# A change to a kernel

A Trainium2 kernel in Tile for eight cores. Each change is traced through the code before it is run; then its result is given, and at the end why.

## The reference

~~~python
import numpy as np
import jax
import jax.numpy as jnp
def _softmax(x, axis=-1):
    return jax.nn.softmax(x, axis=axis)
def _gelu(x):
    return jax.nn.gelu(x, approximate=True)
def _silu(x):
    return jax.nn.silu(x)
def _sigmoid(x):
    return jax.nn.sigmoid(x)
def _layernorm(x, axis=-1, eps=1e-05):
    m = jnp.mean(x, axis=axis, keepdims=True)
    v = jnp.var(x, axis=axis, keepdims=True)
    return (x - m) / jnp.sqrt(v + eps)
def _scatter_add(tgt, idx, src, axis=0):
    return tgt.at[idx].add(src)
def _segment_sum(src, seg, n):
    return jax.ops.segment_sum(src, seg, n)
kernel_name = 'mk_adaln_d1_jaxref_r8_c58ec4'
def setup_float32(seed: int=0):
    np.random.seed(seed)
    _w = jnp.asarray
    def _L0_attn_setup():
        import jax, jax.numpy as jnp
        import numpy as np
        N_HEADS = 16
        HIDDEN = 128
        HEAD_DIM = 64
        BSZ = 4
        SEQ = 128
        SCALE = HEAD_DIM ** (-0.5)
        key = jax.random.key(0)
        k_x, k_q, k_k, k_v, k_o = jax.random.split(key, 5)
        s = HIDDEN ** (-0.5)
        return {'x': jax.random.normal(k_x, (BSZ, SEQ, HIDDEN), dtype=jnp.float32), 'wq': jax.random.normal(k_q, (N_HEADS * HEAD_DIM, HIDDEN), dtype=jnp.float32) * s, 'wk': jax.random.normal(k_k, (N_HEADS * HEAD_DIM, HIDDEN), dtype=jnp.float32) * s, 'wv': jax.random.normal(k_v, (N_HEADS * HEAD_DIM, HIDDEN), dtype=jnp.float32) * s, 'wo': jax.random.normal(k_o, (HIDDEN, N_HEADS * HEAD_DIM), dtype=jnp.float32) * s}
    _L0_attn_in = _L0_attn_setup()
    def _L0_ffn_setup():
        import jax, jax.numpy as jnp
        import numpy as np
        B, T, C = (2, 128, 128)
        H = 512
        E_R, E_S, K = (8, 2, 2)
        def _rmsnorm(x, g):
            eps = jnp.finfo(x.dtype).eps
            return x * jax.lax.rsqrt(jnp.mean(x * x, axis=-1, keepdims=True) + eps) * g
        def _experts_mlp(x, g, W1, b1, W2, b2):
            xn = _rmsnorm(x, g)
            h = jnp.einsum('btc,ech->bteh', xn, W1) + b1
            h = jax.nn.gelu(h, approximate=False)
            return jnp.einsum('bteh,ehc->btec', h, W2) + b2
        key = jax.random.key(0)
        ks = jax.random.split(key, 12)
        s = 0.02
        return {'u': jax.random.normal(ks[0], (B, T, C), dtype=jnp.float32), 'g_shared': jnp.ones((C,), jnp.float32), 'W1_s': jax.random.normal(ks[1], (E_S, C, H), jnp.float32) * s, 'b1_s': jax.random.normal(ks[2], (E_S, H), jnp.float32) * s, 'W2_s': jax.random.normal(ks[3], (E_S, H, C), jnp.float32) * s, 'b2_s': jax.random.normal(ks[4], (E_S, C), jnp.float32) * s, 'g_routed': jnp.ones((C,), jnp.float32), 'W1_r': jax.random.normal(ks[5], (E_R, C, H), jnp.float32) * s, 'b1_r': jax.random.normal(ks[6], (E_R, H), jnp.float32) * s, 'W2_r': jax.random.normal(ks[7], (E_R, H, C), jnp.float32) * s, 'b2_r': jax.random.normal(ks[8], (E_R, C), jnp.float32) * s, 'centroids': jax.random.normal(ks[9], (C, E_R), jnp.float32) * s}
    _L0_ffn_in = _L0_ffn_setup()
    _L0_c = _w((lambda *s: np.random.randn(*s).astype(np.float32) * 0.05)(8, 128))
    _L0_wmod = _w((lambda *s: np.random.randn(*s).astype(np.float32) * 0.05)(128, 6 * 128) * 128 ** (-0.5))
    _d = {'L0_attn_x': _L0_attn_in['x'], 'L0_attn_wq': _L0_attn_in['wq'], 'L0_attn_wk': _L0_attn_in['wk'], 'L0_attn_wv': _L0_attn_in['wv'], 'L0_attn_wo': _L0_attn_in['wo'], 'L0_ffn_g_shared': _L0_ffn_in['g_shared'], 'L0_ffn_W1_s': _L0_ffn_in['W1_s'], 'L0_ffn_b1_s': _L0_ffn_in['b1_s'], 'L0_ffn_W2_s': _L0_ffn_in['W2_s'], 'L0_ffn_b2_s': _L0_ffn_in['b2_s'], 'L0_ffn_g_routed': _L0_ffn_in['g_routed'], 'L0_ffn_W1_r': _L0_ffn_in['W1_r'], 'L0_ffn_b1_r': _L0_ffn_in['b1_r'], 'L0_ffn_W2_r': _L0_ffn_in['W2_r'], 'L0_ffn_b2_r': _L0_ffn_in['b2_r'], 'L0_ffn_centroids': _L0_ffn_in['centroids'], 'L0_c': _L0_c, 'L0_wmod': _L0_wmod}
    _x0 = _d['L0_attn_x']
    _d['L0_attn_x'] = jax.random.normal(jax.random.fold_in(jax.random.key(0), 1), (8, 512, 128), dtype=_x0.dtype)
    del _x0
    return _d
def reference_float32(L0_attn_x, L0_attn_wq, L0_attn_wk, L0_attn_wv, L0_attn_wo, L0_ffn_g_shared, L0_ffn_W1_s, L0_ffn_b1_s, L0_ffn_W2_s, L0_ffn_b2_s, L0_ffn_g_routed, L0_ffn_W1_r, L0_ffn_b1_r, L0_ffn_W2_r, L0_ffn_b2_r, L0_ffn_centroids, L0_c, L0_wmod):
    def _L0_attn_ref(x, wq, wk, wv, wo):
        import jax, jax.numpy as jnp
        import numpy as np
        N_HEADS = 16
        HIDDEN = 128
        HEAD_DIM = 64
        BSZ = 4
        SEQ = 128
        SCALE = HEAD_DIM ** (-0.5)
        bsz, seqlen, _ = x.shape
        xq = jnp.einsum('bsh,oh->bso', x, wq)
        xk = jnp.einsum('bsh,oh->bso', x, wk)
        xv = jnp.einsum('bsh,oh->bso', x, wv)
        xq = xq.reshape(bsz, N_HEADS, seqlen, HEAD_DIM)
        xk = xk.reshape(bsz, N_HEADS, seqlen, HEAD_DIM)
        xv = xv.reshape(bsz, N_HEADS, seqlen, HEAD_DIM)
        scores = jnp.einsum('bhid,bhjd->bhij', xq, xk) * SCALE
        scores = jax.nn.softmax(scores, axis=-1)
        out = jnp.einsum('bhij,bhjd->bhid', scores, xv)
        out = out.reshape(bsz, seqlen, N_HEADS * HEAD_DIM)
        return jnp.einsum('bso,ho->bsh', out, wo)
    def _L0_ffn_ref(u, g_shared, W1_s, b1_s, W2_s, b2_s, g_routed, W1_r, b1_r, W2_r, b2_r, centroids):
        import jax, jax.numpy as jnp
        import numpy as np
        B, T, C = (2, 128, 128)
        H = 512
        E_R, E_S, K = (8, 2, 2)
        def _rmsnorm(x, g):
            eps = jnp.finfo(x.dtype).eps
            return x * jax.lax.rsqrt(jnp.mean(x * x, axis=-1, keepdims=True) + eps) * g
        def _experts_mlp(x, g, W1, b1, W2, b2):
            xn = _rmsnorm(x, g)
            h = jnp.einsum('btc,ech->bteh', xn, W1) + b1
            h = jax.nn.gelu(h, approximate=False)
            return jnp.einsum('bteh,ehc->btec', h, W2) + b2
        h_s = _experts_mlp(u, g_shared, W1_s, b1_s, W2_s, b2_s).sum(axis=-2)
        scores = jax.nn.sigmoid(u @ centroids)
        gpk, i_topk = jax.lax.top_k(scores, K)
        gk = gpk / scores.sum(axis=-1, keepdims=True)
        routed_all = _experts_mlp(u, g_routed, W1_r, b1_r, W2_r, b2_r)
        routed_topk = jnp.take_along_axis(routed_all, i_topk[..., None], axis=2)
        h_r = (gk[..., None] * routed_topk).sum(axis=-2)
        return u + h_s + h_r
    x = L0_attn_x
    mod = (_silu(L0_c) @ L0_wmod).reshape(L0_c.shape[0], 6, 1, -1)
    sa, ca, ga, sb, cb, gb = (mod[:, 0], mod[:, 1], mod[:, 2], mod[:, 3], mod[:, 4], mod[:, 5])
    ga = (2 * (ga >= 0) - 1) * jnp.maximum(jnp.abs(ga), 0.25)
    gb = (2 * (gb >= 0) - 1) * jnp.maximum(jnp.abs(gb), 0.25)
    h = _layernorm(x, axis=-1) * (1 + ca) + sa
    x = x + ga * _L0_attn_ref(h, L0_attn_wq, L0_attn_wk, L0_attn_wv, L0_attn_wo)
    h = _layernorm(x, axis=-1) * (1 + cb) + sb
    x = x + gb * _L0_ffn_ref(h, L0_ffn_g_shared, L0_ffn_W1_s, L0_ffn_b1_s, L0_ffn_W2_s, L0_ffn_b2_s, L0_ffn_g_routed, L0_ffn_W1_r, L0_ffn_b1_r, L0_ffn_W2_r, L0_ffn_b2_r, L0_ffn_centroids)
    return x
_drawn_inputs = setup_float32
def setup_float32(seed=0):
    import zlib
    import numpy as np
    out = dict(_drawn_inputs(seed))
    spreads = {'L0_ffn_g_shared': (1.0, 0.6), 'L0_ffn_g_routed': (1.0, 0.6)}
    factors = {'L0_ffn_W1_s': 2.922,
     'L0_ffn_b1_s': 8.0,
     'L0_ffn_W2_s': 2.837,
     'L0_ffn_b2_s': 8.0,
     'L0_ffn_W1_r': 8.0,
     'L0_ffn_b1_r': 8.0,
     'L0_ffn_W2_r': 8.0,
     'L0_ffn_b2_r': 44.843,
     'L0_ffn_centroids': 8.0}
    for name, (base, spread) in spreads.items():
        noise = np.random.default_rng([zlib.crc32(name.encode()), seed]).standard_normal(out[name].shape)
        drawn = base * np.exp(spread * noise) if base else spread * noise
        out[name] = jnp.asarray(drawn.astype(out[name].dtype))
    for name, factor in factors.items():
        out[name] = (out[name] * factor).astype(out[name].dtype)
    return out
def setup_inputs():
    return {k: jnp.asarray(v).astype(jnp.bfloat16) for k, v in setup_float32(0).items()}
def reference(**inputs):
    out = reference_float32(**{k: v.astype(jnp.float32) for k, v in inputs.items()})
    return jax.tree.map(lambda v: v.astype(jnp.bfloat16), out)
~~~

## The kernel

This version passes the check below.

~~~python
from contextlib import ExitStack
from concourse import mybir, bass
import concourse.tile as tile
from concourse.masks import make_identity
AF = mybir.ActivationFunctionType
ALU = mybir.AluOpType
BF = mybir.dt.bfloat16
F32 = mybir.dt.float32
ET = mybir.EngineType
SHIFT = -40.0
PSUM = bass.MemoryType.PSUM
def input_shard_spec():
    b = ("core_a", "core_b", "hbm")
    return {"L0_attn_x": (b, None, None), "L0_c": (b, None)}
def bc(ap, shape):
    return ap.broadcast_to(shape)
def kernel(tc, ins, outs):
    nc = tc.nc
    out = outs[0]
    V, A, G, T = nc.vector, nc.scalar, nc.gpsimd, nc.tensor
    with ExitStack() as es:
        cp = es.enter_context(tc.tile_pool(name="const", bufs=1))
        wp = es.enter_context(tc.tile_pool(name="work", bufs=2))
        es.enter_context(tc.manual_schedule(engines={ET.PE, ET.Activation, ET.DVE, ET.Pool}))
        xin = ins["L0_attn_x"]
        X0 = cp.tile([128, 128], BF, name="X0")
        X1 = cp.tile([128, 3, 128], BF, name="X1")
        col = cp.tile([128, 3], BF, name="col")
        W3 = [cp.tile([128, 8, 128], BF, name=f"W{i}") for i in range(3)]
        wmA = cp.tile([128, 256], BF, name="wmA")
        wmB = cp.tile([128, 512], BF, name="wmB")
        wo = cp.tile([128, 1024], BF, name="wo")
        b1t = cp.tile([10, 512], BF, name="b1t")
        b2 = cp.tile([10, 128], BF, name="b2")
        cen = cp.tile([128, 8], BF, name="cen")
        W1 = cp.tile([128, 10, 512], BF, name="W1")
        W2 = cp.tile([128, 10, 4, 128], BF, name="W2")
        def xg(g):
            return X0[:] if g == 0 else X1[:, g - 1, :]
        def qkv(i, k):
            return dict(out=W3[i][:], in_=ins[k].rearrange("(b p) c -> p b c" if i == 2 else "(p b) c -> p b c", b=8))
        nc.sync.dma_start(out=X0[:], in_=xin[0].rearrange("(h q p) c -> q h p c", h=2, q=4)[0])
        nc.scalar.dma_start(out=col[:, 0:1], in_=ins["L0_c"].rearrange("a c -> c a"))
        G.dma_start(out=wmA[:], in_=ins["L0_wmod"][:, 0:256])
        nc.sync.dma_start(**qkv(0, "L0_attn_wq"))
        nc.sync.dma_start(**qkv(1, "L0_attn_wk"))
        nc.sync.dma_start(**qkv(2, "L0_attn_wv"))
        for hf in range(2):
            nc.sync.dma_start(out=X1[64 * hf:64 * hf + 64], in_=xin[0, 256 * hf + 64:256 * hf + 256, :].rearrange("(g p) c -> p g c", p=64))
        nc.sync.dma_start(out=wmB[:], in_=ins["L0_wmod"][:, 256:768])
        nc.sync.dma_start(out=wo[:], in_=ins["L0_attn_wo"][:, :])
        nc.sync.dma_start(out=col[:, 1:2], in_=ins["L0_ffn_g_shared"][:].rearrange("(c a) -> c a", a=1))
        nc.sync.dma_start(out=col[:, 2:3], in_=ins["L0_ffn_g_routed"][:].rearrange("(c a) -> c a", a=1))
        nc.sync.dma_start(out=cen[:], in_=ins["L0_ffn_centroids"][:, :])
        nc.sync.dma_start(out=b1t[0:2, :], in_=ins["L0_ffn_b1_s"][:, :])
        nc.sync.dma_start(out=b1t[2:10, :], in_=ins["L0_ffn_b1_r"][:, :])
        nc.sync.dma_start(out=W1[:, 0:2], in_=ins["L0_ffn_W1_s"].rearrange("e c h -> c e h"))
        nc.sync.dma_start(out=W1[:, 2:10], in_=ins["L0_ffn_W1_r"].rearrange("e c h -> c e h"))
        nc.sync.dma_start(out=W2[:, 0:2], in_=ins["L0_ffn_W2_s"].rearrange("e (p k) c -> p e k c", k=4))
        nc.sync.dma_start(out=W2[:, 2:10], in_=ins["L0_ffn_W2_r"].rearrange("e (p k) c -> p e k c", k=4))
        nc.sync.dma_start(out=b2[0:8, :], in_=ins["L0_ffn_b2_r"][:, :])
        nc.sync.dma_start(out=b2[8:10, :], in_=ins["L0_ffn_b2_s"][:, :])
        A.preload_act_table_set("natural_log_exp_and_others")
        warm = cp.tile([128, 512], BF, name="warm")
        V.memset(warm[:], 0.0)
        idf = cp.tile([128, 128], F32, name="idf")
        make_identity(nc, idf[:])
        idb = cp.tile([128, 128], BF, name="idb")
        G.tensor_copy(idb[:], idf[:])
        mhalf = cp.tile([128, 3, 1], F32, name="mhalf")
        G.memset(mhalf[:], -0.5)
        ebase = cp.tile([128, 8], F32, name="ebase")
        G.memset(ebase[:], 2.718281828459045)
        hT, QT, KT, VA, OT = [], [], [], [], []
        for g in range(4):
            hT.append(cp.tile([128, 128], BF, name=f"hT{g}"))
            QT.append(cp.tile([128, 2, 16, 32], BF, name=f"QT{g}"))
            KT.append(cp.tile([128, 2, 16, 32], BF, name=f"KT{g}"))
            VA.append(cp.tile([128, 2, 2, 4, 65], BF, name=f"VA{g}"))
            OT.append(cp.tile([128, 8, 128], BF, name=f"OT{g}"))
            G.memset(VA[g][:, :, :, :, 64:65], 1.0)
        WT = [cp.tile([128, 1024], BF, name=f"WT{i}") for i in range(3)]
        WoT = cp.tile([128, 8, 128], BF, name="WoT")
        mrow = cp.tile([128, 4, 128], F32, name="mrow")
        gbb = cp.tile([128, 128], BF, name="gbb")
        saca = cp.tile([128, 2], F32, name="saca")
        b1T = cp.tile([128, 4, 10], F32, name="b1T")
        cenf = cp.tile([128, 8], F32, name="cenf")
        Rall = cp.tile([128, 8, 2, 4, 1], F32, name="Rall")
        xT = cp.tile([128, 512], BF, name="xT")
        lg = cp.tile([128, 4, 8], F32, name="lg")
        pw = cp.tile([128, 4, 8], F32, name="pw")
        bounce = nc.dram_tensor("bounce", [512, 128], F32)
        base4 = cp.tile([128, 4, 128], F32, name="base4")
        psI = tc.tile_pool(name="psI", bufs=1, space=PSUM)
        pi_ = psI.__enter__()
        bk = [pi_.tile([128, 512], F32, name=f"bk{i}") for i in range(8)]
        def mt(shape, dt, name):
            return pm_.tile(shape, dt, tag="m", name=name)
        def small(name, n=1):
            return wp.tile([128, n], F32, tag=name, name=name)
        def rstd_pool(var, eps, tag):
            e, r = small(tag + "e"), small(tag + "r")
            G.tensor_scalar(e[:], var, eps, None, op0=ALU.add)
            G.tensor_tensor(r[:], e[:], mhalf[:, 0], op=ALU.pow)
            return r
        def rstd_act(var, eps, tag):
            e, r = small(tag + "e"), small(tag + "r")
            A.activation(e[:], var, AF.Ln, bias=eps)
            A.activation(r[:], e[:], AF.Exp, scale=-0.5)
            return r
        def stats(x, mv):
            st = small("bs6", 6)
            V.bn_stats(st[:], x)
            V.bn_aggr(mv, st[:])
        def ln1_t(g, xn):
            pt = mt([128, 128], BF, "pt")
            T.transpose(pt[:], xn[:], idb[:])
            return pt
        def ln1_b(g, pt):
            V.tensor_scalar(hT[g][:], pt[:], saca[:, 1:2], saca[:, 0:1], op0=ALU.mult, op1=ALU.add)
        def wtr(i, pa, pb):
            for b in range(8):
                T.transpose((pa if b < 5 else pb)[:, 128 * (b % 5):128 * (b % 5) + 128], W3[i][:, b, :], idb[:])
        def wev(i, pa, pb):
            for cp_, p, lo, n in ((V.tensor_copy, pa, 0, 5), (A.copy, pb, 5, 3)):
                cp_(WT[i][:].rearrange("h (c b q) -> h b c q", b=8, c=16)[:, lo:lo + n], p[:, 0:128 * n].rearrange("h (b c q) -> h b c q", b=n, c=16))
        def qkm(g, i, half, pq):
            for c in range(8):
                pos = 4 * (c % 2) + c // 2
                for hf in range(2):
                    T.matmul(pq[64 * hf:64 * hf + 64, 64 * pos:64 * pos + 64], lhsT=WT[i][:, 64 * (8 * half + c):64 * (8 * half + c) + 64],
                             rhs=hT[g][:, 64 * hf:64 * hf + 64], start=True, stop=True)
        def qkc(g, i, half, pq, copy, pp=slice(0, 2), lo=0, hi=8):
            copy((QT, KT)[i][g][:, pp, 8 * half + lo:8 * half + hi, :], pq[:].rearrange("p (c q t) -> p q c t", c=8, q=2)[:, pp, lo:hi, :])
        def qk(g, i, half, copy):
            pq = mt([128, 512], F32, "pq")
            qkm(g, i, half, pq)
            qkc(g, i, half, pq, copy)
        def vproj(g, hf, copy):
            wv = WT[2][:].rearrange("p (i j r) -> p i j r", i=2, j=4)
            pv = mt([128, 512], F32, "pv")
            for pp in range(2):
                for j in range(4):
                    T.matmul(pv[32 * j:32 * j + 32, 256 * pp:256 * pp + 256], lhsT=hT[g][:, 64 * hf + 32 * pp:64 * hf + 32 * pp + 32],
                             rhs=wv[:, :, j, :], start=True, stop=True, tile_position=(0, 32 * j))
            copy(VA[g][:, hf, :, :, 0:64], pv[:].rearrange("p (a b d) -> p a b d", a=2, b=4))
        St, Pt, Ot = {}, {}, {}
        def S_(n):
            q, jb = n // 4, n % 4
            g, pp = q // 2, q % 2
            S = St[n] = ps_.tile([128, 2, 512], F32, tag="s", name="S")
            for hd in range(2):
                T.matmul(S[:, hd, :], lhsT=KT[g][64 * hd:64 * hd + 64, pp, 4 * jb:4 * jb + 4, :],
                         rhs=QT[g][64 * hd:64 * hd + 64, pp, :, :], start=True, stop=True)
        def E_(n):
            P = Pt[n] = wp.tile([128, 2, 512], BF, tag="P", name="P", bufs=6)
            A.activation(P[:], St.pop(n)[:], AF.Exp, scale=0.125, bias=SHIFT)
        def AV_(n):
            q, jb = n // 4, n % 4
            g, pp = q // 2, q % 2
            if jb == 0:
                Ot[q] = po_.tile([128, 2, 512], F32, tag="o", name="O")
            P = Pt.pop(n)
            O = Ot[q][:, :, 0:260].rearrange("p h (b d) -> p h b d", b=4)
            for hd in range(2):
                for ib in range(4):
                    T.matmul(O[:, hd, ib, :], lhsT=P[:, hd, 128 * ib:128 * ib + 128], rhs=VA[g][:, hd, pp, jb, :],
                             start=(jb == 0 and ib == 0), stop=(jb == 3 and ib == 3), skip_group_check=True)
            if jb == 3:
                norm(q)
        Ons = {}
        def norm(q):
            O = Ot.pop(q)[:, :, 0:260].rearrange("p h (b d) -> p h b d", b=4)
            V.reciprocal(Rall[:, q], O[:, :, :, 64:65])
            On = Ons[q] = wp.tile([128, 2, 4, 64], BF, tag="On", name="On", bufs=4)
            V.tensor_mul(On[:], O[:, :, :, 0:64], bc(Rall[:, q], [128, 2, 4, 64]))
        def otr(q):
            g, pp = q // 2, q % 2
            pT = mt([128, 2, 2, 128], BF, "pT")
            for hd in range(2):
                for i2 in range(2):
                    T.transpose(pT[:, hd, i2, :], Ons[q][:, hd, 2 * i2:2 * i2 + 2, :], idb[:])
            dst = OT[g][:].rearrange("p k (h q t) -> p h k q t", h=2, q=2)[:, :, :, pp, :]
            V.tensor_copy(dst, pT[:].rearrange("p h i (c t) -> p h (i c) t", c=4))
        st = [dict() for _ in range(4)]
        def post1(g):
            py = st[g]["py"] = mt([128, 128], F32, "py")
            T.matmul(py[:], lhsT=idb[:], rhs=xg(g), start=True, stop=False)
            for k in range(8):
                T.matmul(py[:], lhsT=OT[g][:, k, :], rhs=WoT[:, k, :], start=False, stop=(k == 7))
        def post2(g):
            py = st[g]["py"]
            mv = small("mv", 2)
            stats(py[:], mv[:])
            x1 = st[g]["x1"] = wp.tile([128, 128], F32, tag="x1", name="x1")
            V.tensor_copy(x1[:], py[:])
            r = rstd_pool(mv[:, 1:2], 1e-5, "b")
            u = st[g]["u"] = wp.tile([128, 128], F32, tag="u", name="u")
            G.tensor_scalar(u[:], x1[:], mv[:, 0:1], r[:], op0=ALU.subtract, op1=ALU.mult)
            G.tensor_mul(u[:], u[:], mrow[:, 2, :])
            G.tensor_add(u[:], u[:], mrow[:, 1, :])
        def msq(u):
            junk = wp.tile([128, 128], F32, tag="junk", name="junk")
            ms = small("ms")
            V.tensor_tensor_reduce(junk[:], u[:], u[:], 1.0 / 128, 0.0, op0=ALU.mult, op1=ALU.add, accum_out=ms[:])
            return ms
        def post3(g):
            u = st[g]["u"]
            r2 = rstd_pool(msq(u)[:], 1.1920929e-07, "c")
            ur = st[g]["ur"] = wp.tile([128, 128], BF, tag="ur", name="ur")
            G.tensor_scalar(ur[:], u[:], r2[:], None, op0=ALU.mult)
        def post4(g):
            pt = mt([128, 128], BF, "ptu")
            T.transpose(pt[:], st[g]["ur"][:], idb[:])
            V.tensor_copy(xT[:].rearrange("c (h q t) -> c h q t", h=2, q=4)[:, :, g, :], pt[:].rearrange("c (h t) -> c h t", h=2))
        def post5(g):
            u, x1 = st[g]["u"], st[g]["x1"]
            pu = mt([128, 128], F32, "pu")
            T.transpose(pu[:], u[:], idf[:])
            uT = st[g]["uT"] = wp.tile([128, 128], F32, tag="uT", name="uT")
            V.tensor_copy(uT[:], pu[:])
            bs = wp.tile([128, 128], F32, tag="bs", name="bs")
            G.tensor_mul(bs[:], u[:], mrow[:, 3, :])
            G.tensor_add(bs[:], bs[:], x1[:])
            for hf in range(2):
                nc.sync.dma_start(out=bounce[256 * hf + 64 * g:256 * hf + 64 * g + 64, :], in_=bs[64 * hf:64 * hf + 64, :])
        def post6(g):
            pl = mt([128, 8], F32, "pl")
            T.matmul(pl[:], lhsT=st[g]["uT"][:], rhs=cenf[:], start=True, stop=True)
            V.tensor_copy(lg[:, g, :], pl[:])
            nl = small("nl", 8)
            V.tensor_scalar(nl[:], lg[:, g, :], -1.0, 87.0, op0=ALU.mult, op1=ALU.min)
            if g < 3:
                A.activation(pw[:, g, :], nl[:], AF.Exp)
            else:
                G.tensor_tensor(pw[:, g, :], ebase[:], nl[:], op=ALU.pow)
        def chain1(g):
            py = st[g]["py"]
            mv = small("mv", 2)
            stats(py[:], mv[:])
            r = rstd_pool(mv[:, 1:2], 1e-5, "b")
            tt = wp.tile([128, 128], F32, tag="tt", name="tt")
            V.scalar_tensor_tensor(tt[:], in0=py[:], scalar=mv[:, 0:1], in1=mrow[:, 2, :], op0=ALU.subtract, op1=ALU.mult)
            x1 = st[g]["x1"] = wp.tile([128, 128], F32, tag="x1", name="x1")
            V.tensor_copy(x1[:], py[:])
            st[g]["tt"], st[g]["r"] = tt, r
        def chain2(g):
            u = st[g]["u"] = wp.tile([128, 128], F32, tag="u", name="u")
            V.scalar_tensor_tensor(u[:], in0=st[g]["tt"][:], scalar=st[g]["r"][:], in1=mrow[:, 1, :], op0=ALU.mult, op1=ALU.add)
            st[g]["r2"] = rstd_pool(msq(u)[:], 1.1920929e-07, "c")
        def chain3(g):
            ur = st[g]["ur"] = wp.tile([128, 128], BF, tag="ur", name="ur")
            V.tensor_scalar(ur[:], st[g]["u"][:], st[g]["r2"][:], None, op0=ALU.mult)
        def warmup(k, n=512):
            for _ in range(k):
                T.matmul(bk[7][:, 0:n], lhsT=warm[:, 0:128], rhs=warm[:, 0:n], start=True, stop=True)
        warmup(7)
        mv0 = cp.tile([128, 2], F32, name="mv0")
        stats(X0[:], mv0[:])
        r0 = rstd_act(mv0[:, 1:2], 1e-5, "a")
        cf = small("cf")
        sl = small("sl")
        shl = cp.tile([128, 2], BF, name="shl")
        V.tensor_scalar(cf[:], col[:, 0:1], -87.0, None, op0=ALU.max)
        A.activation(sl[:], cf[:], AF.Exp, scale=-1.0)
        xn0 = wp.tile([128, 128], BF, tag="xn0", name="xn0")
        V.tensor_scalar(xn0[:], X0[:], mv0[:, 0:1], r0[:], op0=ALU.subtract, op1=ALU.mult)
        V.tensor_scalar(sl[:], sl[:], 1.0, None, op0=ALU.add)
        V.reciprocal(sl[:], sl[:])
        V.tensor_scalar(cf[:], col[:, 0:1], 1.0, None, op0=ALU.mult)
        V.tensor_scalar(shl[:, 0:1], sl[:], cf[:], None, op0=ALU.mult)
        V.scalar_tensor_tensor(shl[:, 1:2], in0=sl[:], scalar=cf[:], in1=shl[:, 0:1], op0=ALU.mult, op1=ALU.subtract)
        pt0 = bk[0][:].bitcast(BF)
        T.transpose(pt0[:, 0:128], xn0[:], idb[:])
        pm = bk[1]
        pwb = [bk[i][:].bitcast(BF) for i in range(2, 6)]
        wtr(0, pwb[0], pwb[1])
        warmup(2)
        for k in range(2):
            for q in range(2):
                T.matmul(pm[:, k:k + 1], lhsT=wmA[:, 128 * k:128 * k + 128], rhs=shl[:, q:q + 1], start=(q == 0), stop=(q == 1))
        wev(0, pwb[0], pwb[1])
        V.tensor_copy(saca[:, 0:1], pm[:, 0:1])
        V.tensor_scalar(saca[:, 1:2], pm[:, 1:2], 1.0, None, op0=ALU.add)
        V.tensor_scalar(hT[0][:], pt0[:, 0:128], saca[:, 1:2], saca[:, 0:1], op0=ALU.mult, op1=ALU.add)
        wtr(1, pwb[2], pwb[3])
        qkm(0, 0, 0, bk[6])
        qkm(0, 0, 1, bk[7])
        wev(1, pwb[2], pwb[3])
        qkc(0, 0, 0, bk[6], V.tensor_copy, slice(0, 1))
        qkc(0, 0, 1, bk[7], A.copy, slice(0, 1))
        qkm(0, 1, 0, bk[0])
        qkm(0, 1, 1, bk[1])
        qkc(0, 1, 0, bk[0], V.tensor_copy, slice(0, 1))
        qkc(0, 0, 1, bk[7], A.copy, slice(1, 2))
        qkc(0, 0, 0, bk[6], A.copy, slice(1, 2))
        qkc(0, 1, 1, bk[1], V.tensor_copy, slice(0, 1))
        qkc(0, 1, 0, bk[0], V.tensor_copy, slice(1, 2))
        qkc(0, 1, 1, bk[1], V.tensor_copy, slice(1, 2))
        psI.__exit__(None, None, None)
        pm_ = es.enter_context(tc.tile_pool(name="psM", bufs=2, space=PSUM, reuse_waits="tile"))
        psO = tc.tile_pool(name="psO", bufs=1, space=PSUM, reuse_waits="tile", side="right")
        po_ = psO.__enter__()
        psS = tc.tile_pool(name="psS", bufs=2, space=PSUM, reuse_waits="tile")
        ps_ = psS.__enter__()
        def wvt():
            p2 = mt([128, 1024], BF, "pw2")
            for b in range(8):
                T.transpose(p2[:, 128 * b:128 * b + 128], W3[2][:, b, :], idb[:])
            V.tensor_copy(WT[2][:], p2[:])
        S_(0)
        E_(0)
        S_(1)
        bg = {n: [] for n in range(33)}
        mvs = cp.tile([128, 3, 2], F32, name="mvs")
        r13 = cp.tile([128, 3, 1], F32, name="r13")
        xns = [cp.tile([128, 128], BF, name=f"xn{g}") for g in range(1, 4)]
        def ln1_rest():
            for g in range(3):
                stats(X1[:, g, :], mvs[:, g, :])
            G.tensor_scalar(r13[:], mvs[:, :, 1:2], 1e-5, None, op0=ALU.add)
            G.tensor_tensor(r13[:], r13[:], mhalf[:], op=ALU.pow)
            for g in range(3):
                G.tensor_scalar(xns[g][:], X1[:, g, :], mvs[:, g, 0:1], r13[:, g], op0=ALU.subtract, op1=ALU.mult)
        def late_const():
            prow = mt([128, 512], F32, "prow")
            for q in range(2):
                T.matmul(prow[:], lhsT=bc(shl[:, q:q + 1], [128, 128]), rhs=wmB[:], start=(q == 0), stop=(q == 1))
            V.tensor_copy(mrow[:], prow[:].rearrange("p (k c) -> p k c", k=4))
            for k in (0, 3):
                m = mrow[:, k, :]
                ge = wp.tile([128, 128], F32, tag="ge", name="ge")
                lt = wp.tile([128, 128], F32, tag="lt", name="lt")
                hi = wp.tile([128, 128], F32, tag="hi", name="hi")
                lo = wp.tile([128, 128], F32, tag="lo", name="lo")
                G.tensor_scalar(ge[:], m, 0.0, None, op0=ALU.is_ge)
                G.tensor_scalar(lt[:], m, 0.0, None, op0=ALU.is_lt)
                G.tensor_scalar(hi[:], m, 0.25, None, op0=ALU.max)
                G.tensor_scalar(lo[:], m, -0.25, None, op0=ALU.min)
                G.tensor_mul(ge[:], ge[:], hi[:])
                G.tensor_mul(lt[:], lt[:], lo[:])
                G.tensor_add(m, ge[:], lt[:])
            G.tensor_scalar(mrow[:, 2, :], mrow[:, 2, :], 1.0, None, op0=ALU.add)
            G.tensor_copy(gbb[:], mrow[:, 3, :])
        def late_b1():
            p = mt([128, 4, 10], BF, "pb1")
            for k in range(4):
                T.transpose(p[:, k, :], b1t[:].rearrange("e (p k) -> e k p", k=4)[:, k, :], idb[0:10, 0:10])
            V.tensor_copy(b1T[:], p[:])
            G.tensor_copy(cenf[:], cen[:])
        def w1s(e0, e1):
            V.tensor_scalar(W1[:, e0:e1], W1[:, e0:e1], col[:, 1 + (e0 >= 2):2 + (e0 >= 2)], None, op0=ALU.mult)
        def w2s(e):
            V.tensor_mul(W2[:, e], W2[:, e], bc(gbb[:].rearrange("p (a c) -> p a c", a=1), [128, 4, 128]))
        def b2s():
            G.tensor_mul(b2[:], b2[:], gbb[0:10, :])
        def add(n, f, *a):
            bg[n].append(lambda: f(*a))
        def hTn(g):
            ln1_b(g, ln1_t(g, xns[g - 1]))
        def ga_wo(h):
            def f():
                p = mt([128, 512], BF, "pwo")
                for k in range(4):
                    T.transpose(p[:, 128 * k:128 * k + 128], wo[:, 512 * h + 128 * k:512 * h + 128 * k + 128], idb[:])
                V.tensor_mul(WoT[:, 4 * h:4 * h + 4], p[:].rearrange("p (k c) -> p k c", k=4), bc(mrow[:, 0:1, :], [128, 4, 128]))
            return f
        C = V.tensor_copy
        add(0, ln1_rest)
        add(0, wvt)
        add(1, vproj, 0, 0, C)
        add(2, vproj, 0, 1, C)
        add(2, late_const)
        add(3, hTn, 1)
        add(4, qk, 1, 0, 0, C)
        add(5, qk, 1, 0, 1, C)
        add(5, qk, 1, 1, 0, C)
        add(7, otr, 0)
        add(7, qk, 1, 1, 1, C)
        add(8, vproj, 1, 0, A.copy)
        add(8, vproj, 1, 1, C)
        for g in (1, 2):
            b = 8 * g
            add(b, hTn, g + 1)
            add(b + 2 + (g == 1), qk, g + 1, 0, 0, C)
            add(b + 3 + (g == 1), qk, g + 1, 0, 1, C)
            add(b + 4 + (g == 1), qk, g + 1, 1, 0, C)
            add(b + 6, qk, g + 1, 1, 1, C)
            add(b + 7, vproj, g + 1, 0, A.copy)
            add(b + 8, vproj, g + 1, 1, C)
        for q in range(1, 7):
            bg[4 * q + 6 - (q > 4)].insert(0, lambda q=q: otr(q))
        add(9, ga_wo(0))
        add(11, ga_wo(1))
        for g in range(2):
            p = 8 * g + 11 + 2 * (g == 0)
            add(p, post1, g)
            bg[p + 1].insert(0, lambda g=g: post2(g))
            add(p + 4, post3, g)
            add(p + 6, post4, g)
            add(p + 5, post5, g)
            add(p + 6, post6, g)
        add(26, post1, 2)
        bg[27].insert(0, lambda: chain1(2))
        add(28, chain2, 2)
        add(29, chain3, 2)
        add(30, post4, 2)
        add(30, post5, 2)
        add(31, post6, 2)
        add(15, late_b1)
        add(24, w1s, 0, 2)
        add(25, w1s, 2, 5)
        add(26, w1s, 5, 8)
        add(27, w1s, 8, 10)
        add(27, b2s)
        avs = {4: [0, 1], 5: [2], 6: [3], 7: [4], 8: [5, 6], 22: [20, 21]}
        for n in range(9, 32):
            avs.setdefault(n, [n - 2 if n < 22 else n - 1])
        for n in range(33):
            if n == 32:
                AV_(31)
                for f in bg[n]:
                    f()
                break
            if n + 1 < 32 and n > 0:
                S_(n + 1)
            if n > 0:
                E_(n)
            for k in avs.get(n, []):
                AV_(k)
            for f in bg[n]:
                f()
            if n > 23:
                dm = mt([128, 256], F32, "dm")
                T.matmul(dm[:], lhsT=idb[:], rhs=warm[:, 0:256], start=True, stop=True)
        psS.__exit__(None, None, None)
        psH = es.enter_context(tc.tile_pool(name="psH", bufs=4, space=PSUM, reuse_waits="tile"))
        acc = cp.tile([128, 4, 128], F32, name="acc")
        G4 = cp.tile([128, 4, 10], F32, name="G4")
        gT = cp.tile([10, 512], F32, name="gT")
        gTb = cp.tile([10, 512], BF, name="gTb")
        GTs, Ys = {}, {}
        ORD = [0, 2, 3, 4, 5, 6, 7, 8, 9, 1]
        def up(i, lo=0, hi=256, rep=1):
            e, hb = ORD[i // 4], i % 4
            if i not in GTs:
                GTs[i] = wp.tile([128, 512], BF, tag="gl", name="gl", bufs=18)
            n = hi - lo
            H = psH.tile([128, 2, n], F32, tag="h", name="H")
            for _ in range(rep):
                T.matmul(H[:], lhsT=W1[:, e, :].rearrange("c (p k) -> c k p", k=4)[:, hb, :],
                         rhs=xT[:].rearrange("c (h t) -> c h t", h=2)[:, :, lo:hi], start=True, stop=True)
            A.activation(GTs[i][:].rearrange("p (h t) -> p h t", h=2)[:, :, lo:hi], H[:], AF.Gelu, bias=b1T[:, hb, e:e + 1])
        def down(i):
            k, hb = i // 4, i % 4
            e = ORD[k]
            if hb == 0:
                Ys[k] = psY.tile([128, 4, 128], F32, tag="y", name="Y")
            for t in range(4):
                T.matmul(Ys[k][:, t, :], lhsT=GTs[i][:].rearrange("h (p t) -> h t p", t=4)[:, t, :], rhs=W2[:, e, hb, :],
                         start=(hb == 0 and t == 0), stop=(hb == 3 and t == 3), skip_group_check=True)
        def router():
            sc = wp.tile([128, 4, 8], F32, tag="sc", name="sc")
            m8 = wp.tile([128, 4, 8], F32, tag="m8", name="m8")
            mk = wp.tile([128, 4, 8], F32, tag="mk", name="mk")
            sm = wp.tile([128, 4, 1], F32, tag="sm", name="sm")
            gt = wp.tile([128, 4, 10], F32, tag="gt", name="gt")
            V.memset(gt[:, :, 8:10], 1.0)
            for g in range(4):
                V.max(m8[:, g, :], lg[:, g, :])
            V.tensor_tensor(mk[:], lg[:], bc(m8[:, :, 1:2], [128, 4, 8]), op=ALU.is_ge)
            V.tensor_scalar(sc[:], pw[:], 1.0, None, op0=ALU.add)
            V.reciprocal(sc[:], sc[:])
            V.reduce_sum(sm[:], sc[:], axis=mybir.AxisListType.X)
            V.tensor_mul(mk[:], mk[:], sc[:])
            V.reciprocal(sm[:], sm[:])
            V.tensor_mul(gt[:, :, 0:8], mk[:], bc(sm[:], [128, 4, 8]))
            return gt
        def router1(gt):
            pg = mt([10, 4, 128], F32, "pg")
            for g in range(4):
                T.transpose(pg[:, g, :], gt[:, g, :], idf[:])
            V.tensor_copy(gT[:].rearrange("e (h q t) -> e q h t", h=2, q=4), pg[:].rearrange("e q (h t) -> e q h t", h=2))
            G.tensor_copy(gTb[:], gT[:])
        def router2():
            p4 = mt([128, 4, 10], F32, "p4")
            for t in range(4):
                T.transpose(p4[:, t, :], gT[:].rearrange("e (p t) -> e t p", t=4)[:, t, :], idf[0:10, 0:10])
            V.tensor_copy(G4[:], p4[:])
        def bias2():
            pb = mt([128, 4, 128], F32, "pb")
            for t in range(4):
                T.matmul(pb[:, t, :], lhsT=gTb[:].rearrange("e (p t) -> e t p", t=4)[:, t, :], rhs=b2[:], start=True, stop=True)
            V.tensor_add(acc[:], acc[:], pb[:])
        def combine(k):
            e = ORD[k]
            for t in range(4):
                V.scalar_tensor_tensor(acc[:, t, :], in0=Ys[k][:, t, :], scalar=G4[:, t, e - 2:e - 1], in1=acc[:, t, :], op0=ALU.mult, op1=ALU.add)
        NE = 10
        for i in range(4):
            up(i, 0, 192)
        otr(7)
        post1(3)
        chain1(3)
        for i in range(4, NE):
            up(i, 0, 192, 2 if i < NE - 2 else 4)
        chain2(3)
        post5(3)
        chain3(3)
        post6(3)
        post4(3)
        psO.__exit__(None, None, None)
        psY = es.enter_context(tc.tile_pool(name="psY", bufs=2, space=PSUM, side="right", reuse_waits="tile"))
        for i in range(NE):
            up(i, 192, 256, 2)
            if i == 4:
                nc.sync.dma_start(out=base4[:], in_=bounce[:, :].rearrange("(p t) c -> p t c", t=4))
                w2s(0)
            if i == 7:
                w2s(2)
        L = 6
        for i in range(NE, 40 + L):
            if i < 40:
                up(i)
            if i == NE:
                for j in range(NE - L):
                    down(j)
                V.tensor_copy(acc[:], Ys[0][:])
                gt = router()
            down(i - L)
            k = (i - L) // 4
            if i - L == 4:
                w2s(3)
            if i - L == 5:
                w2s(4)
            if i == 12:
                router1(gt)
            if i == 15:
                router2()
                combine(1)
            if i == 17:
                bias2()
            if (i - L) % 4 == 3:
                if 1 < k < 9:
                    combine(k)
                if 1 <= k < 7:
                    w2s(ORD[k + 3])
                if k == 5:
                    V.tensor_add(acc[:], acc[:], base4[:])
        OB = [cp.tile([128, 2, 128], BF, name=f"OB{h}") for h in range(2)]
        for h in range(2):
            V.tensor_add(OB[h][:], Ys[9][:, 2 * h:2 * h + 2, :], acc[:, 2 * h:2 * h + 2, :])
        every = [cp.tile([128, 8, 256], BF, name=f"every{h}") for h in range(2)]
        with tc.collective(replica_groups=[list(range(8))], shared_outs=[e[:] for e in every], sems=2) as cc:
            for h in range(2):
                cc.remote_dma_broadcast_einops(every[h][:], OB[h][:].rearrange("p g c -> p (g c)"), remote_sem=cc.sems[h], repeat="R p f -> S p R f")
            for h in range(2):
                cc.wait_inc(cc.sems[h], 16, acquire=[every[h][:]])
        for h in range(2):
            nc.sync.dma_start(out=out.rearrange("b (p t) c -> p b t c", t=4)[:, :, 2 * h:2 * h + 2, :], in_=every[h][:].rearrange("p b (t c) -> p b t c", t=2))
~~~

## The check

Each version is built for the chip and then run in the instruction-level simulator with its race detector on. The run must end, and the outputs must be finite and agree with the reference within bounds. A version can fail by a data race, a semaphore race, a deadlock, NaN or inf, wrong values, a read of memory that it has not written, or a refusal by the build. The simulator fills memory that was never written with NaN and refuses most reads of bytes that still belong to an earlier tile. Tile gives a tile its slot at its first write; tiles of one tag take their slots in the order in which the code first writes them, while other ready work may be reordered; a deadlock over slots is found when the kernel is built.

## Change 1, to the kernel above

~~~diff
--- before.py
+++ after.py
@@ -90,6 +90,7 @@
         xT = cp.tile([128, 512], BF, name="xT")
         lg = cp.tile([128, 4, 8], F32, name="lg")
         pw = cp.tile([128, 4, 8], F32, name="pw")
+        nl = cp.tile([128, 4, 8], F32, name="nl")
         bounce = nc.dram_tensor("bounce", [512, 128], F32)
         base4 = cp.tile([128, 4, 128], F32, name="base4")
         psI = tc.tile_pool(name="psI", bufs=1, space=PSUM)
@@ -145,6 +146,20 @@
                     T.matmul(pv[32 * j:32 * j + 32, 256 * pp:256 * pp + 256], lhsT=hT[g][:, 64 * hf + 32 * pp:64 * hf + 32 * pp + 32],
                              rhs=wv[:, :, j, :], start=True, stop=True, tile_position=(0, 32 * j))
             copy(VA[g][:, hf, :, :, 0:64], pv[:].rearrange("p (a b d) -> p a b d", a=2, b=4))
+        VS = {}
+        def vfull(g, hf, copy):
+            if hf == 0:
+                VS[g] = wp.tile([128, 16, 65], BF, tag="VS", name="VS")
+                G.memset(VS[g][:, :, 64:65], 1.0)
+            pv = mt([128, 512], F32, "pv")
+            T.matmul(pv[:], lhsT=hT[g][:], rhs=WT[2][:, 512 * hf:512 * hf + 512], start=True, stop=True)
+            copy(VS[g][:].rearrange("p (j k) d -> p j k d", j=4)[:, :, 2 * hf:2 * hf + 2, 0:64], pv[:].rearrange("p (j r d) -> p j r d", j=4, r=2))
+            if hf == 1:
+                vb = nc.dram_tensor(f"vb{g}", [128, 1040], BF)
+                nc.sync.dma_start(out=vb[:, :], in_=VS[g][:].rearrange("p c d -> p (c d)"))
+                for h in range(4):
+                    nc.sync.dma_start(out=VA[g][:, h // 2, h % 2, :, :].rearrange("p k d -> p (k d)"),
+                                      in_=vb[32 * h:32 * h + 32, :].rearrange("t (j x) -> j t x", j=4))
         St, Pt, Ot = {}, {}, {}
         def S_(n):
             q, jb = n // 4, n % 4
@@ -229,12 +244,11 @@
             pl = mt([128, 8], F32, "pl")
             T.matmul(pl[:], lhsT=st[g]["uT"][:], rhs=cenf[:], start=True, stop=True)
             V.tensor_copy(lg[:, g, :], pl[:])
-            nl = small("nl", 8)
-            V.tensor_scalar(nl[:], lg[:, g, :], -1.0, 87.0, op0=ALU.mult, op1=ALU.min)
-            if g < 3:
-                A.activation(pw[:, g, :], nl[:], AF.Exp)
-            else:
-                G.tensor_tensor(pw[:, g, :], ebase[:], nl[:], op=ALU.pow)
+            V.tensor_scalar(nl[:, g, :], lg[:, g, :], -1.0, 87.0, op0=ALU.mult, op1=ALU.min)
+            if g == 2:
+                A.activation(pw[:, 0:3, :], nl[:, 0:3, :], AF.Exp)
+            elif g == 3:
+                G.tensor_tensor(pw[:, g, :], ebase[:], nl[:, g, :], op=ALU.pow)
         def chain1(g):
             py = st[g]["py"]
             mv = small("mv", 2)
@@ -372,51 +386,47 @@
         add(1, vproj, 0, 0, C)
         add(2, vproj, 0, 1, C)
         add(2, late_const)
-        add(3, hTn, 1)
-        add(4, qk, 1, 0, 0, C)
-        add(5, qk, 1, 0, 1, C)
-        add(5, qk, 1, 1, 0, C)
-        add(7, otr, 0)
-        add(7, qk, 1, 1, 1, C)
-        add(8, vproj, 1, 0, A.copy)
+        add(4, hTn, 1)
+        add(5, qk, 1, 0, 0, C)
+        add(5, qk, 1, 0, 1, A.copy)
+        add(6, otr, 0)
+        add(6, qk, 1, 1, 0, C)
+        add(6, qk, 1, 1, 1, A.copy)
+        add(7, vproj, 1, 0, A.copy)
+        add(7, hTn, 2)
         add(8, vproj, 1, 1, C)
+        add(9, otr, 1)
+        add(9, ga_wo(0))
+        add(10, ga_wo(1))
+        add(12, hTn, 3)
         for g in (1, 2):
             b = 8 * g
-            add(b, hTn, g + 1)
-            add(b + 2 + (g == 1), qk, g + 1, 0, 0, C)
-            add(b + 3 + (g == 1), qk, g + 1, 0, 1, C)
-            add(b + 4 + (g == 1), qk, g + 1, 1, 0, C)
-            add(b + 6, qk, g + 1, 1, 1, C)
-            add(b + 7, vproj, g + 1, 0, A.copy)
-            add(b + 8, vproj, g + 1, 1, C)
-        for q in range(1, 7):
-            bg[4 * q + 6 - (q > 4)].insert(0, lambda q=q: otr(q))
-        add(9, ga_wo(0))
-        add(11, ga_wo(1))
-        for g in range(2):
-            p = 8 * g + 11 + 2 * (g == 0)
+            add(b + (1 if g == 1 else 0), vfull, g + 1, 0, A.copy)
+            add(b + 1, vfull, g + 1, 1, C)
+            add(b + 3, qk, g + 1, 0, 0, C)
+            add(b + 3, qk, g + 1, 0, 1, C)
+            add(b + 4, qk, g + 1, 1, 0, C)
+            add(b + 4, qk, g + 1, 1, 1, A.copy)
+        for q in range(2, 7):
+            bg[4 * q + 5].insert(0, lambda q=q: otr(q))
+        for g in range(3):
+            p = (13, 21, 26)[g]
             add(p, post1, g)
-            bg[p + 1].insert(0, lambda g=g: post2(g))
-            add(p + 4, post3, g)
-            add(p + 6, post4, g)
-            add(p + 5, post5, g)
-            add(p + 6, post6, g)
-        add(26, post1, 2)
-        bg[27].insert(0, lambda: chain1(2))
-        add(28, chain2, 2)
-        add(29, chain3, 2)
-        add(30, post4, 2)
-        add(30, post5, 2)
-        add(31, post6, 2)
-        add(15, late_b1)
+            bg[p + 1].insert(0, lambda g=g: chain1(g))
+            add(p + 2 + (g < 2), chain2, g)
+            add(p + 3 + 2 * (g < 2), chain3, g)
+            add(p + 4 + 3 * (g < 2), post4, g)
+            add(p + 4 + 3 * (g < 2), post5, g)
+            add(p + 5 + 3 * (g < 2), post6, g)
+        add(18, late_b1)
         add(24, w1s, 0, 2)
         add(25, w1s, 2, 5)
         add(26, w1s, 5, 8)
         add(27, w1s, 8, 10)
         add(27, b2s)
-        avs = {4: [0, 1], 5: [2], 6: [3], 7: [4], 8: [5, 6], 22: [20, 21]}
-        for n in range(9, 32):
-            avs.setdefault(n, [n - 2 if n < 22 else n - 1])
+        avs = {4: [0, 1], 5: [2, 3], 6: [4], 7: [5, 6]}
+        for n in range(8, 32):
+            avs[n] = [n - 1]
         for n in range(33):
             if n == 32:
                 AV_(31)
@@ -431,7 +441,7 @@
                 AV_(k)
             for f in bg[n]:
                 f()
-            if n > 23:
+            if n > 25:
                 dm = mt([128, 256], F32, "dm")
                 T.matmul(dm[:], lhsT=idb[:], rhs=warm[:, 0:256], start=True, stop=True)
         psS.__exit__(None, None, None)
~~~

### Trace

1. Hunks in order.
- Hunk 1: new const tile `nl` [128,4,8] F32.
- Hunk 2: new `vfull`. It touches work tag "VS" (2 slots), one "m" PSUM tile per call, DRAM `vb2`/`vb3` [128,1040] and `VA[g]`.
- Hunk 3: `post6` writes `nl[:, g, :]`; one Exp for groups 0..2 at g == 2; the pow stays for g == 3.
- Hunk 4: a new background table. Groups 2 and 3 use `vfull`; groups 0 and 1 move from `post2`/`post3` to `chain1..3`; otr, ga_wo, late_b1 and AV timing move.
- Hunk 5: `dm` only for n > 25.

2. `nl` and `pw`. Slices are written by DVE in post6(0) at n=21, post6(1) at 29 and post6(2) at 31. The Exp then reads `nl[:, 0:3, :]`, so all 24 columns have a writer first. post6(3) runs after the loop, writes slice 3 and then the Pool pow. `router()` comes later still and finds `pw` complete. The removed work tag "nl" has no other user, and both operands are SBUF, legal for ACT and Pool.

3. Does `vfull` produce the values `vproj` did? In `vproj`, partition 32j+t, slot (hf, pp, 2i+r, d) holds token 64hf+32pp+t, column 512i+128j+64r+d.
- In `vfull`, half hf multiplies by `WT[2][:, 512*hf:512*hf+512]`. The PSUM column 128j+64r+d goes to `VS` chunk 4j+2hf+r. So i = hf, and k = 2i+r equals the jb index.
- The dump row t is (j, k, d) with 260 elements per j. The load for h takes rows 32h..32h+31 as "j t x", so partition 32j+t gets token 32h+t = 64(h//2)+32(h%2)+t.
- Trip h=0 gives token 0 at partition 0. Trip h=3, j=3, t=31 gives token 127 at partition 127, slot (1,1).
- Equal, with the same single bf16 rounding.

4. The ones column: `G.memset(VS[g][:, :, 64:65], 1.0)` fills all 16 chunks. The two copies fill k in {0,1} and {2,3} of each j, d 0..63. Thus all 1040 columns are written before the store reads them. `VA` column 64 is overwritten by 1.0, the value it had.

5. Shapes of the DMA: destination [128,260], source [4,32,260]. This needs a 128 = 4·32 match. The X0 load has the same form, destination [128,128] from [2,64,128], so the builder takes such a pair by flattening. The SBUF side keeps its partitions in dim 0; later steps stay inside 260 contiguous elements. The Trainium skill warns only of SBUF patterns whose later dims step partitions. Source row runs are 520 B.

6. Is store-then-load of `vb` ordered? The Trainium skill states that two DMAs on one queue are not ordered; the completion semaphore must be waited for. `bounce` is also an `nc.dram_tensor`, stored by sync DMAs in `post5` and loaded into `base4` in a later sync DMA with no hand-written wait. Tile must therefore derive that wait from the accesses to the handle. `vb` is made by the same call and accessed by slices in the same way, so the dependency is tracked likewise. The names differ by g, so the handles are two.

7. Slots of "VS": two tiles (g = 2, 3), two slots, no reuse. SBUF growth is about 4 KiB, small.

8. PSUM and engines in `vfull`: pv is [128,512] F32, one bank; the matmul has K=128, M=128, N=512. ACT reads pv for half 0, DVE for half 1, different tiles. SBUF writes in bf16 are allowed. The `qk` copies on ACT write [128,2,8,32], the same dims as the DVE form.

9. Producer before consumer across the loop (S(n+1) is traced in trip n).
- hTn(1) at 4, qk(1) at 5 and 6; S(8) is at 7. vproj(1) at 7 and 8; AV(8) is at 9.
- hTn(2) at 7, vfull(2) at 9, qk(2) at 11 and 12; S(16) is at 15, AV(16) at 17.
- hTn(3) at 12, vfull(3) at 16 and 17, qk(3) at 19 and 20; S(24) is at 23, AV(24) at 25.
- All four qk calls exist for each of groups 1 to 3. The AV matmul reads `VA[g][:, hd, pp, jb, :]` after the DMAs in trace order, so it waits for them.

10. AV coverage: trip 4 [0,1], 5 [2,3], 6 [4], 7 [5,6], then n-1 for 8..31, and 31 at trip 32. Each occurs once, in order. P tiles outstanding peak at 5 (trip 4, E(4) before AV(0)), against 6 buffers. Every AV(k) follows E(k). norm(q) falls at 5, 8, 12, 16, 20, 24, 28 and 32.

11. otr: 0 at 6, 1 at 9, then 13, 17, 21, 25 and 29, each after its norm. otr(7) is after the loop. post1(0) at 13 needs otr 0, 1 and ga_wo at 9 and 10. post1(1) at 21 needs otr 2 and 3 (13, 17). post1(2) at 26 needs 4 and 5 (21, 25). On slots: On(q) is read before On(q+4) is written. "o" with one buffer is next written after norm in order.

12. Could the two "m" slots deadlock? Only py outlives its entry in the background table.
- Trip 13 is otr(2), post1(0); trip 14 starts its list with chain1(0). No "m" tile lies between.
- Trip 21 is otr(4), post6(0), post1(1); trip 22 starts with chain1(1).
- Trip 26 is chain3(1), post1(2), w1s, then `dm`, one tile in the other slot that nothing reads; trip 27 starts with chain1(2). There is no third tile before py is released.
No cycle forms.

13. Work tags with two slots.
- x1, tt and r: g=0 at 14, g=1 at 22, g=2 at 27. x1(0) is last read by post5(0) at 20, tt(0) at 16. x1(3) after the loop needs x1(1), read at 28.
- u: 16, 24, 28; u(0) is last read at 20, u(1) at 28.
- Trip 28 is post4(1), post5(1), chain2(2); ur(2) at 29 reuses ur(0), read at 20.
- uT(2) at 30 reuses uT(0), read at 21.
All releases precede the reusing write in order.

14. Constants: cenf moves to trip 18, before post6(0) at 21. mrow is finished on Pool from trip 2, and chain1(0) at 14 waits on that data. b1T is first used after the loop. `chain1` on groups 0 and 1 takes the same operands as on 2 and 3: one PSUM tensor, SBUF mrow. With `chain2` it computes (py-m)·(1+cb)·r + sb, the value `post2` had.

15. Tail: chain3(2) at 29 and post4(2) at 30 finish xT for columns 0..191 of each half, before `up(0, 0, 192)`. bounce still receives all four groups before its load. Fewer `dm` tiles change timing only.

16. No fault was found. The riskiest new access is the load of `VA[g]` from `vb` after its store. It is closed by the tracked dependency that `bounce[:, :]` into `base4` already relies on, with the index match of step 3. The forecast is a pass; the remaining doubt is DRAM tracking and the build's handling of the sync queue.

Verdict before the run: it passes the check (chance of passing: 88 in 100).

### Result

The version passed the check.

## Why change 1 passed

A near version gave wrong values:

~~~text
AssertionError: relative error 7.485050e-02 > 2e-2
assert 0.07485049970467911 < 0.02
~~~

From that version to this one:

~~~diff
--- before.py
+++ after.py
@@ -154,5 +154,5 @@
             pv = mt([128, 512], F32, "pv")
             T.matmul(pv[:], lhsT=hT[g][:], rhs=WT[2][:, 512 * hf:512 * hf + 512], start=True, stop=True)
-            copy(VS[g][:, 8 * hf:8 * hf + 8, 0:64], pv[:].rearrange("p (c d) -> p c d", c=8))
+            copy(VS[g][:].rearrange("p (j k) d -> p j k d", j=4)[:, :, 2 * hf:2 * hf + 2, 0:64], pv[:].rearrange("p (j r d) -> p j r d", j=4, r=2))
             if hf == 1:
                 vb = nc.dram_tensor(f"vb{g}", [128, 1040], BF)
~~~

The easiest break is the order of the V columns in `vfull`. `vproj` and the keys both need partition 32j+t, slot k to hold the 64-column block 8(k//2)+2j+(k%2). The loads split a `VS` row with `"t (j x) -> j t x"`, so partition group j receives chunks 4j to 4j+3. A PSUM column 128j+64r+d must therefore go to chunk 4j+2hf+r. The copy into `[:, :, 2 * hf:2 * hf + 2, 0:64]` of the `"p (j k) d -> p j k d"` view does that.

The near version copied in natural order into `VS[g][:, 8 * hf:8 * hf + 8, 0:64]`, so group j, slot k got block 4j+k. Only four of the 16 pairs agree: blocks 0 and 1 at j=0, and 14 and 15 at j=3. The other twelve pair attention weights with another block's values, of the same token and finite. Only groups 2 and 3 use `vfull`, which fits a moderate, finite error: 7.485050e-02 against 2e-2. That copy is the only differing line. The rule, that V must follow the block order of K, comes from the code.

The `vb` store and loads also need ordering, since one DMA queue gives none between a store and a load that reads what it wrote. Tile supplies it, as for `bounce`.

The trace in hindsight. The forecast was right. Step 3 decided it: it followed the column through chunk 4j+2hf+r and the load back to the slot that `vproj` filled, exactly the mapping that the near version lacked. No step that the result turns on is false. Step 5's "warns only of SBUF patterns whose later dims step partitions" is too narrow: the Trainium skill's DMA page also warns of an SBUF pattern that runs past the end of its tensor and of a destination that names an element twice. Neither occurs in these loads, which stay inside 260 elements and name each once. Step 5 ("so the builder takes such a pair by flattening") and step 6 ("Tile must therefore derive that wait") were inferences from the X0 load and from `bounce`, not from printed builder code. The pass settles both doubts for the build and the simulator: the [128,260] from [4,32,260] load is accepted, and the detector found no unordered access to `vb`. No run on a chip is shown.

To carry over. When a layout formed by many small matmuls is rebuilt by one wide matmul and a DRAM bounce, follow a middle column index through copy, dump and load, and compare it with the order of the operand it is paired with, since blocks at the two ends can agree by chance.
